# A change to a kernel

A Trainium2 kernel in raw Bass. Each change is traced through the code before it is run; then its result is given, and at the end why.

## The inputs

From the reference program:

~~~python
kernel_name = 'mk_gps_d1_gnn_r8_cc8d86'
~~~

The reference program's inputs, by name, type and shape:

~~~text
x: float32 [1250, 512]
src: int32 [41250]
dst: int32 [41250]
L0_gnn_lin_W: float32 [512, 512]
L0_gnn_lin_b: float32 [512]
L0_gnn_lin_a: float32 [512]
L0_gnn_conv_W1: float32 [2, 512, 512]
L0_gnn_conv_b1: float32 [2, 512]
L0_gnn_conv_a: float32 [2]
L0_gnn_conv_W2: float32 [2, 512, 512]
L0_gnn_conv_b2: float32 [2, 512]
L0_gnn_bn_gamma: float32 [2, 512]
L0_gnn_bn_beta: float32 [2, 512]
L0_mix_w_qkv: float32 [512, 1536]
L0_mix_w_out: float32 [512, 512]
L0_mix_b_out: float32 [512]
L0_mix_ln_scale: float32 [512]
L0_ffn_gfc1_w: float32 [512, 512]
L0_ffn_gfc1_b: float32 [512]
L0_ffn_gfc2_w: float32 [8, 512]
L0_ffn_gfc2_b: float32 [8]
L0_ffn_W1: float32 [256, 512]
L0_ffn_b1: float32 [256]
L0_ffn_W2: float32 [512, 256]
L0_ffn_b2: float32 [512]
L0_ffn_ln_g: float32 [512]
L0_ffn_ln_b: float32 [512]
L0_ffn_tv_W1: float32 [8, 256, 512]
L0_ffn_tv_b1: float32 [8, 256]
L0_ffn_tv_W2: float32 [8, 512, 256]
L0_ffn_tv_b2: float32 [8, 512]
L0_ffn_tv_ln_g: float32 [8, 512]
L0_ffn_tv_ln_b: float32 [8, 512]
~~~

## The kernel

This version passes the check below. Parts that the changes do not touch are left out, as marked.

~~~python
from contextlib import ExitStack
import concourse.bass as bass
from concourse import mybir
F32 = mybir.dt.float32
F16 = mybir.dt.float16
I32 = mybir.dt.int32
ALU = mybir.AluOpType
ACT = mybir.ActivationFunctionType
AX = mybir.AxisListType
N, D, H, F, E, L, EDGES = 1250, 512, 8, 256, 8, 2, 41250
DH = D // H
P = 125
T = N // P
P16 = P // 16 * 16
KB = D // 128
FB = F // 128
CH = 2 * P
J = N // CH
COLS = EDGES // P
WIN = 50
NWIN = N // WIN
NW = P
WC = 16
BAND = 8
SPAN = BAND * T
RUN = 4
KEYS = COLS + WC
WK = T * WIN
OH_S, OH_D = WC * 128, WC * SPAN
OHS = 2 * (OH_S + OH_D)
HT = T // 2
LN_EPS, BN_EPS, LN_MERGE = 1e-5, 1e-5, 0.03
F16_EXACT = 2048.0
LO_TILES = 8
TURN = {"xn": 0, "mix": HT, "bn": HT + 1, "x2": HT + 1 + 2 * L, "out": 2 * HT + 1 + 2 * L}
BN_PARTS = ((0, KB - 1), (KB - 1, KB))
S_X, S_W, S_H, S_K, S_Q, S_M = 16.0, 256.0, 1 / 16, 256.0, 1024.0, 256.0
S_XW = 1 / (S_X * S_W)
COL = {}
# ... lines 40 to 42 left out
NCOL = sum(n for _, n in COL.values())
WEIGHTS = ["lin", "k", "q", "v", "out", "up0", "down0", "up1", "down1", "gate"]
SLOTS = 3
PE_EXPERTS = 4
WINDOWS = {"k": 2, "v": 2, "mix": 1}
USES = {
# ... lines 49 to 57 left out
RING = {"n": 2, "t": 4, "x": 2, "y": 2}
BANKS_FROM = {"q": ("t", "k", 17), "agg0": ("n", "mix", 9), "ffn2": ("t", "ffn1", 9)}
def before(family, phase, who=None, high=False):
    total = 0
    for name, uses, by, hi in USES[family]:
        if name == phase:
            return total
        if (who is None or by == who) and (hi or not high):
            total += uses
    raise KeyError(phase)
def pool_scales(t):
    return t % 2 == 1 and t < T - 2
def entry(family, phase):
    return next(u for u in USES[family] if u[0] == phase)
def first_window(phase):
    at = 0
    for name, per in WINDOWS.items():
        if name == phase:
            return at
        at += per * J
    raise KeyError(phase)
DONE_EARLY = first_window("mix") * WIN // P
def window_list(phase, i, part=0, parts=1):
    n = WINDOWS.get(phase, 0)
    own = range(n * part // parts, n * (part + 1) // parts)
    first = first_window(phase) if n else 0
    return [(n * i + (first + c), (n * i + first + c if isinstance(i, int) else first + c) % 2) for c in own]
assert sum(WINDOWS.values()) * J == NWIN and J == HT
READER = {"lin": ("t", "lin"), "k": ("t", "k"), "q": ("n", "q"), "v": ("n", "v"), "out": ("n", "m"), "up0": ("t", "up0"),
          "down0": ("t", "down0"), "up1": ("t", "up1"), "down1": ("t", "down1"), "gate": ("t", "gate")}
def gps_block(nc, dram):
    with ExitStack() as ctx:
        def sb(name, shape, dt=F32):
            return ctx.enter_context(nc.sbuf_tensor(name, shape, dt))
        def sem(name):
            return ctx.enter_context(nc.semaphore(name))
        ps = ctx.enter_context(nc.psum_tensor("ps", [128, 8, 512], F32))
        def bank(family, slot):
            if family == "t":
                return ps[:, slot, 0:CH]
            return ps[:, {"n": 0, "x": 4, "y": 6}[family] + slot, :]
        x = sb("x", [P, T, D])
        r1 = sb("r1", [128, T * D])
        r2 = sb("r2", [128, T * D])
# ... lines 102 to 105 left out
        def nat32(r):
            return r[0:P].rearrange("p (t c) -> p t c", t=T)
        def nat16(r):
            return r[0:P].bitcast(F16).rearrange("p (h t c) -> p h t c", h=2, t=T)
        def tr32(r):
            return r[:, 0:KB * N].rearrange("p (k n) -> p k n", k=KB)
        def tr16(r, blocks=KB):
            return r[:, 0:blocks * N].bitcast(F16).rearrange("p (h k n) -> p h k n", h=2, k=blocks)
        xn_nat, xn_t = nat32(r5), tr16(r1)
# ... lines 115 to 124 left out
        stage = sb("stage", [128, KB * D])
        wm32 = stage[:, :].rearrange("p (w n) -> p w n", w=2)
        wslot = sb("wslot", [128, SLOTS, 2, KB, D], F16)
# ... lines 128 to 142 left out
        ident = sb("ident", [128, 128])
# ... lines 144 to 164 left out
        std = sb("std", [128, T])
        lin_minus = sb("lin_minus", [128, 2 * KB])
        eps = sb("eps", [128, 3])
        rstd = sb("rstd", [128, T])
# ... lines 169 to 184 left out
        gfc2 = sb("gfc2", [128, KB, E])
        ints = r2[0:P, 0:2 * COLS].bitcast(I32).rearrange("p (a c) -> p a c", a=2)
        heads_i = r2[0:P, 700:700 + COLS].bitcast(I32)
        heads_lt = r2[0:NWIN, 1100:1100 + COLS]
        iota_i = r2[0:P, 1500:1500 + WK + NWIN].bitcast(I32)
        src_tile = r2[0:P, 2200:2200 + COLS]
        first = r2[0:NWIN, 2800:2802]
        lin_neg = r2[:, 3000:3000 + KB * CH].rearrange("p (m n) -> p m n", m=KB)
        first_i = r2[0:NWIN, 2802:2803].bitcast(I32)
        def col(name, i=0, n=1):
            return cols[:, COL[name][0] + i:COL[name][0] + i + n]
        got_edges, got_cols, got_rows, got_w = sem("got_edges"), sem("got_cols"), sem("got_rows"), sem("got_w")
        got_x = [sem(f"got_x{i}") for i in range(HT)]
# ... lines 198 to 202 left out
        def sems(*names):
            return (sem(n) for n in names)
        w_scaled, w_high, w_split = sems("w_scaled", "w_high", "w_split")
        lin_high, lin_low, lin_neg_ready = sems("lin_high", "lin_low", "lin_neg_ready")
        consts, iotas = sems("consts", "iotas")
        dve_step, pool_step = sems("dve_step", "pool_step")
        firsts, firsts_row, window_ready = sems("firsts", "firsts_row", "window_ready")
# ... lines 210 to 213 left out
        var_ready, std_ready, norm_ready, ln_done = sems("var_ready", "std_ready", "norm_ready", "ln_done")
# ... lines 215 to 219 left out
        xb_ready, b2_added, scaled, out_ready, last_ready = sems("xb_ready", "b2_added", "scaled", "out_ready", "last_ready")
        def wait_full(eng, family, phase, i):
            eng.wait_ge(full[family], before(family, phase) + i + 1)
        def wait_high(eng, family, phase, i):
            eng.wait_ge(high[family], before(family, phase, high=True) + i + 1)
        def wait_done(eng, family, phase, n):
            who = entry(family, phase)[2]
            eng.wait_ge(free[family, who], RING[family] + before(family, phase, who) + n)
        def wait_bank(pe, family, phase, i, slot):
            names = [u[0] for u in USES[family]]
            _, _, who, _ = entry(family, phase)
            pe.wait_ge(free[family, who], before(family, phase, who) + i + 1)
            if names.index(phase):
                last, uses, by, _ = USES[family][names.index(phase) - 1]
                if by != who:
                    pe.wait_ge(free[family, by], before(family, last, by) + uses + slot + 1)
            if phase in BANKS_FROM and slot < 2:
                family, last, uses = BANKS_FROM[phase]
                wait_done(pe, family, last, uses + slot)
        def wait_slot(eng, i):
            if i >= SLOTS:
                family, phase = READER[WEIGHTS[i - SLOTS]]
                eng.wait_ge(full[family], before(family, phase) + entry(family, phase)[1])
        def weight(name):
            return wslot[:, WEIGHTS.index(name) % SLOTS]
        def wait_weight(pe, name):
            pe.wait_ge(w_split, WEIGHTS.index(name))
        def quarter(ap, m):
            return ap.rearrange("p (k n) -> p k n", k=KB)[:, :, m * 128:(m + 1) * 128]
        def load_x(queue, pair):
            for lo, hi in ((0, P16), (P16, P)):
                queue.dma_start(x[lo:hi, 2 * pair:2 * pair + 2, :], dram["x"][lo:hi, 2 * pair:2 * pair + 2, :]).then_inc(got_x[pair], 16)
        block = ctx.enter_context(nc.Block())
        @block.sync
        def _(sp):
            load_x(sp, 0)
            sp.dma_start(stage[:, :], dram["w_lin"]).then_inc(got_w, 16)
            load_x(sp, 2)
            sp.dma_start(cols[:, :], dram["cols"]).then_inc(got_cols, 16)
            load_x(sp, 4)
            for lo, hi in ((0, P16), (P16, P)):
                sp.dma_start(ints[lo:hi], dram["edges"][lo:hi]).then_inc(got_edges, 16)
                sp.dma_start(heads_i[lo:hi], dram["heads"][lo:hi]).then_inc(got_edges, 16)
            sp.dma_start(gfc2[:, :, :], dram["gfc2"]).then_inc(got_tvrow, 16)
            for i, name in enumerate(WEIGHTS[1:], 1):
                if i == 1:
                    sp.wait_ge(lin_low, KB)
                else:
                    sp.wait_ge(w_split, i - 1)
                sp.dma_start(stage[:, :], dram["w_" + name]).then_inc(got_w, 16)
                if i == 1:
                    for lo, hi in ((0, P16), (P16, P)):
                        sp.dma_start(rows[lo:hi, 0:2, :], dram["mix_rows"][lo:hi]).then_inc(got_rows, 16)
            sp.wait_ge(mixed, T)
            sp.dma_start(rows[:, :, :], dram["ln_rows"][:, 0:2]).then_inc(got_ln, 16)
            sp.wait_ge(adj_ready, 1)
            sp.dma_start(b2_row, dram["ln_rows"][:, 2]).then_inc(got_ln, 16)
            sp.wait_ge(w_split, len(WEIGHTS) - 1)
            sp.dma_start(stage[:, :], dram["w_ffn"]).then_inc(got_wm, 16)
            sp.wait_ge(full["t"], before("t", "gate"))
            sp.dma_start(tvrow, dram["tv_rows"]).then_inc(got_tvrow, 16)
            for w in range(2):
                sp.dma_start(tv[:, w], dram["tv"][:, w]).then_inc(got_tv, 16)
            for t in range(T):
                if t < T - 1:
                    sp.wait_ge(out_ready, t + 1)
                else:
                    sp.wait_ge(last_ready, 1)
                sp.dma_start(dram["out"][:, t, :], x2_nat[:, t, :]).then_inc(stored, 16)
            sp.wait_ge(stored, 16 * T)
        @block.tensor
        def _(pe):
# ... lines 292 to 298 left out
            def window(w, slot):
                pe.wait_ge(off_ready, w + 1)
                _, at = nc.values_load_multi_w_load_instructions(
                    offsets[0:1, slot, :], engines=[mybir.EngineType.PE], min_val=0, max_val=WK - SPAN,
                    skip_runtime_bounds_check_because="clamped to the window where they are made")
                pe.wait_ge(adj_freed, w + 1)
                nc.tensor.matmul(ps[:, 6 + slot, 0:WK], zeros[:, :], iota_mem[0:1, 0:WK], start=True, stop=False)
                pe.wait_ge(oh_ready, w + 1)
                for c in range(WC):
                    mm_ = nc.tensor.matmul(ps[:, 6 + slot, bass.ds(at[c], SPAN)], oh_s[:, slot, c, :], oh_d[:, slot, c, :],
                                           start=False, stop=(c == WC - 1))
                mm_.then_inc(adj_full, 1)
            def windows(phase, i, part=0, parts=1):
                for w, slot in window_list(phase, i, part, parts):
                    window(w, slot)
            def passes(out, stat_, mov, blocks, start=True, stop=True):
                n = 0
                for b in range(blocks):
                    for hs, hm in ((0, 0), (0, 1), (1, 0)):
                        last = nc.tensor.matmul(out, stat_(hs, b), mov(hm, b), start=start and n == 0,
                                                stop=stop and n == 3 * blocks - 1)
                        n += 1
                return last
            def product(phase, i, slot, w, m, mov, chunk):
                wait_bank(pe, "t", phase, i, slot)
                passes(bank("t", slot), lambda h, b: w[:, h, b, m * 128:(m + 1) * 128],
                       lambda h, b: mov[:, h, b, chunk], KB).then_inc(full["t"], 1)
            def product_chunk(phase, w, mov, j, chunk):
                for m in range(KB):
                    product(phase, KB * j + m, m, w, m, mov, chunk)
            def transposed(phase, w, mov, ready=None, chunks=J):
                with pe.Fori(0, chunks) as j:
                    if ready:
                        ready(j)
                    product_chunk(phase, w, mov, j, bass.ts(j, CH))
            def natural_tile(phase, mov, w, t):
                wait_bank(pe, "n", phase, t, t % 2)
                passes(bank("n", t % 2)[0:P, :], lambda h, b: mov[:, h, b, t * P:(t + 1) * P], lambda h, b: w[:, h, b, :], KB
                       ).then_inc(full["n"], 1)
            def natural(phase, mov, w, blocks=KB, ready=None):
                with pe.Fori(0, HT) as i:
                    if ready:
                        ready(i)
                    for c in range(2):
                        wait_bank(pe, "n", phase, 2 * i + c, c)
                        passes(bank("n", c)[0:P, :], lambda h, b: mov[:, h, b, bass.ts(2 * i + c, P)],
                               lambda h, b: w[:, h, b, :], blocks).then_inc(full["n"], 1)
            def flip_tile_to_t(family, phase, src, t):
                wait_bank(pe, family, phase, t, t % 2)
                for m in range(KB):
                    mm_ = nc.tensor.transpose(bank(family, t % 2)[:, m * P:(m + 1) * P],
                                              src[:, t, m * 128:(m + 1) * 128], ident[0:P, 0:P])
                mm_.then_inc(full[family], 1)
            def flip_tile_to_nat(family, phase, src, t, ready=None):
                wait_bank(pe, family, phase, t, t % 2)
                for m in range(KB):
                    if ready:
                        ready(m)
                    mm_ = nc.tensor.transpose(bank(family, t % 2)[0:P, m * 128:(m + 1) * 128],
                                              src[:, m, t * P:(t + 1) * P], ident[:, :])
                mm_.then_inc(full[family], 1)
            pe.wait_ge(consts, 1)
            for g in range(HT):
                for t in (2 * g, 2 * g + 1):
                    pe.wait_ge(ln_done, t + 1)
                    flip_tile_to_t("x", "xn", xn_nat, t)
                if g:
                    wait_done(pe, "x", "xn", 2 * g)
                    for m in range(KB):
                        pe.wait_ge(lin_low, m + 1)
                        product("lin", KB * (g - 1) + m, m, weight("lin"), m, xn_t, slice((g - 1) * CH, g * CH))
            pe.wait_ge(firsts, 1)
            nc.tensor.matmul(ps[0:1, 7, 0:NWIN], first[:, 1:2], ident[0:NWIN, 0:NWIN], start=True, stop=True).then_inc(firsts_row, 1)
            wait_done(pe, "x", "xn", T)
            product_chunk("lin", weight("lin"), xn_t, J - 1, slice((J - 1) * CH, N))
            wait_weight(pe, "k")
            for j in range(J):
                for m in range(KB):
                    product("k", KB * j + m, m, weight("k"), m, xn_t, slice(j * CH, (j + 1) * CH))
                    if KB * j + m:
                        windows("k", *divmod(KB * j + m - 1, KB), KB)
# ... lines 380 to 405 left out
            def flip_q(t):
                pe.wait_ge(q_soft, t + 1)
                flip_tile_to_t("x", "qt", q_nat, t)
# ... lines 409 to 427 left out
            def low_count(h):
                return lo_a[:, h] if h < LO_TILES else lo_b[:, h - LO_TILES]
            def add_tiles(m, tiles, counts, chunk, start=False, stop=False):
                for h in tiles:
                    for p in range(2):
                        last = nc.tensor.matmul(bank("t", m), gnn_nat[:, p, h, m * 128:(m + 1) * 128], counts(h)[:, chunk],
                                                start=(start and h == 0 and p == 0), stop=(stop and h == tiles[-1] and p == 1))
                return last
            def first_sums(blocks):
                for m in blocks:
                    wait_bank(pe, "t", "agg0", m, m)
                    add_tiles(m, range(T - 1), lambda h: adj[:, h], slice(0, CH), start=True)
# ... lines 440 to 462 left out
                def chunk_sums(j, chunk, tiles):
                    for m in range(KB):
                        if len(tiles) == T:
                            wait_bank(pe, "t", phase, KB * j + m, m)
                        last = add_tiles(m, tiles, lambda h: adj[:, h], chunk, start=True, stop=not general)
                        if general:
                            last = add_tiles(m, range(T), low_count, chunk, stop=True)
                        last.then_inc(full["t"], 1)
# ... lines 471 to 523 left out
            pe.wait_ge(g_vec, 1)
            nc.tensor.matmul(ps[0:P, 7, :], grow[:, :], tvrow[:, 2, :], start=True, stop=True).then_inc(b2_sum, 1)
            pe.wait_ge(got_tv, 32)
            for k in range(PE_EXPERTS):
# ... lines 528 to 535 left out
                    product("ffn1", J * m + j, (J * m + j) % 4, w1m, m, x2_t, slice(j * CH, (j + 1) * CH))
            pe.wait_ge(wm_split, FB + 2)
            natural("ffn2", hid_t, w2m, blocks=FB, ready=lambda i: pe.wait_ge(tmp_free, KB + 2 * KB * J + J + i + 1))
        @block.scalar
        def _(act):
            nc.scalar.preload_act_table(ACT.Sqrt)
            for pair in (1, 3):
                load_x(act, pair)
            def split_weight(name):
                i = WEIGHTS.index(name)
                act.wait_ge(w_scaled, i)
                wait_slot(act, i)
                nc.scalar.activation(wslot[:, i % SLOTS, 0].rearrange("p k n -> p (k n)"), stage[:, :], ACT.Copy
                                     ).then_inc(w_high, 1)
            def windows(phase, i, part=0, parts=1):
                for w, slot in window_list(phase, i, part, parts):
                    act.wait_ge(adj_full, w + 3)
                    nc.scalar.activation(adj[:, :, bass.ts(w, WIN)], ps[0:P, 6 + slot, 0:WK].rearrange("p (d h) -> p h d", h=T),
                                         ACT.Copy, accum_out=adj_sum[:, bass.ds(w, 1)]).then_inc(adj_freed, 1)
            def deviations(lo, hi, turn, rows_=P, scaled=0):
                act.wait_ge(var_ready, turn + 1)
                nc.scalar.activation(std[0:rows_, lo:hi], mv[0:rows_, lo:hi, 1], ACT.Sqrt,
                                     bias=eps[0:rows_, scaled:scaled + 1], scale=S_X ** -2 if scaled == 1 else 1.0
                                     ).then_inc(std_ready, 1)
            def high_tile_nat(family, phase, dst, scale, t, slot):
                wait_full(act, family, phase, t)
                nc.scalar.activation(dst[:, 0, t, :], bank(family, slot)[0:P, :], ACT.Copy, scale=scale
                                     ).then_inc(high[family], 1)
            def normalize(dst, src, t):
                nc.scalar.activation(dst[:, t, :], src[:, t, :], ACT.Identity, bias=shift[0:P, t:t + 1],
                                     scale=rstd[0:P, t:t + 1]).then_inc(ln_done, 1)
            def high_tile_t(phase, dst, t, scale=1.0):
                wait_full(act, "x", phase, t)
                nc.scalar.activation(dst[:, 0, :, t * P:(t + 1) * P],
                                     bank("x", t % 2)[:, 0:KB * P].rearrange("p (k n) -> p k n", k=KB), ACT.Copy,
                                     scale=scale).then_inc(high["x"], 1)
            def high_lin(m):
                act.wait_ge(got_w, 16)
                nc.scalar.activation(quarter(wslot[:, 0, 0].rearrange("p k n -> p (k n)"), m), quarter(stage[:, :], m), ACT.Copy,
                                     scale=S_W).then_inc(lin_high, 1)
            def lin_chunk(j):
                chunk = slice(j * CH, (j + 1) * CH)
                for m in range(KB):
                    wait_full(act, "t", "lin", KB * j + m)
                    if j:
                        act.wait_ge(lin_out, KB * (j - 1) + m + 1)
                    nc.scalar.activation(lin_neg[:, m, :], bank("t", m), ACT.Relu, bias=lin_minus[:, m:m + 1], scale=-S_XW)
                    nc.scalar.activation(gnn_t[:, m, chunk], bank("t", m), ACT.Relu, bias=col("lin_b", m), scale=S_XW
                                         ).then_inc(free["t", "act"], 1)
            act.wait_ge(consts, 1)
            deviations(0, 2, TURN["xn"], scaled=1)
            high_lin(0)
            deviations(2, 4, TURN["xn"] + 1, scaled=1)
            high_tile_t("xn", xn_t, 0)
            high_lin(1)
            high_tile_t("xn", xn_t, 1)
            high_lin(2)
            high_lin(3)
            for g in range(1, HT):
                if g + 1 < HT:
                    deviations(2 * g + 2, 2 * g + 4, TURN["xn"] + g + 1, scaled=1)
                for t in (2 * g, 2 * g + 1):
                    high_tile_t("xn", xn_t, t)
                if g == 1:
                    act.wait_ge(got_cols, 16)
                    act.wait_ge(lin_neg_ready, 1)
                if g == HT - 1:
                    nc.scalar.preload_act_table(ACT.Exp)
                lin_chunk(g - 1)
            lin_chunk(HT - 1)
            split_weight("q")
            with act.Fori(0, J) as j:
                for m in range(KB):
                    windows("k", j, m, KB)
                    if m % 2 == 0:
                        high_tile_nat("x", "x0", gnn_nat, S_X, 2 * j + m // 2, m // 2)
# ... lines 612 to 658 left out
            def prelu(phase, turn, dst, bias):
                def product(i, m):
                    wait_full(act, "t", phase, i + m)
                    act.wait_ge(tmp_free, i + (turn + m + 1))
                    nc.scalar.activation(act_tmp[:, m, :], bank("t", m), ACT.Identity, bias=bias(m), scale=1 / S_W
                                         ).then_inc(free["t", "act"], 1)
                def top(j, m):
                    act.wait_ge(prelu_out, KB * j + (turn + m + 1))
                    nc.scalar.activation(dst[:, 0, m, bass.ts(j, CH)], act_tmp[:, m, :], ACT.Copy).then_inc(hid_high, 1)
                with act.Fori(0, J) as j:
                    for m in range(KB):
                        product(KB * j, m)
                        if m:
                            top(j, m - 1)
                    top(j, KB - 1)
            def hidden(i):
                m, j = divmod(i, J)
                wait_full(act, "t", "ffn1", i)
                act.wait_ge(tmp_free, 2 * KB * J + i + 1)
                for out in (hid_t[:, 0, m, j * CH:(j + 1) * CH], act_tmp[:, i % KB, :]):
                    last = nc.scalar.activation(out, bank("t", i % KB), ACT.Relu, bias=b1m[:, m:m + 1], scale=1 / S_W)
                last.then_inc(free["t", "act"], 1)
            def relu_chunk(layer, chunk, lo=0, hi=KB):
                for m in range(lo, hi):
                    nc.scalar.activation(gnn_t[:, m, chunk], gnn_t[:, m, chunk], ACT.Relu, bias=bn_shift[:, m:m + 1],
                                         scale=bn_scale[:, m:m + 1]).then_inc(layer_out, 1)
            for layer in range(L):
                def high_sums(i, chunk):
                    for m in range(KB):
                        wait_full(act, "t", f"agg{layer}", i + m)
                        nc.scalar.activation(h_t[:, 0, m, chunk], bank("t", m), ACT.Copy, scale=S_H / S_X
                                             ).then_inc(high["t"], 1)
# ... lines 691 to 705 left out
                def down_out(i, m, chunk):
                    wait_full(act, "t", f"down{layer}", i + m)
                    nc.scalar.activation(gnn_t[:, m, chunk], bank("t", m), ACT.Identity,
                                         bias=col("b2", KB * layer + m), scale=1 / (S_W * S_H)).then_inc(free["t", "act"], 1)
# ... lines 710 to 729 left out
            def gate_chunk(j):
                for m in range(KB):
                    wait_full(act, "t", "gate", KB * j + m)
                    nc.scalar.activation(bank("t", m), bank("t", m), ACT.Relu, bias=col("gfc1_b", m), scale=S_XW,
                                         accum_out=gsum[:, m, j:j + 1]).then_inc(free["t", "act"], 1)
# ... lines 735 to 771 left out
        def _(dve):
            steps = [0]
            def then(ins):
                ins.then_inc(dve_step, 1)
                steps[0] += 1
                dve.wait_ge(dve_step, steps[0])
            def first_column(w):
                return dve.value_load(window_at[0:1, w:w + 1], min_val=0, max_val=COLS)
# ... lines 780 to 803 left out
            def low(out, src, hi, scale=1.0):
                if isinstance(scale, float) and scale == 1.0:
                    return nc.vector.tensor_tensor(out, src, hi, ALU.subtract)
                return nc.vector.scalar_tensor_tensor(out, src, scale, hi, ALU.mult, ALU.subtract)
            def low_tile_nat(family, phase, dst, scale, t, slot):
                wait_high(dve, family, phase, t)
                low(dst[:, 1, t, :], bank(family, slot)[0:P, :], dst[:, 0, t, :], scale).then_inc(free[family, "dve"], 1)
            def aggregate(lo, hi):
                for t_ in range(lo, hi):
                    last = nc.vector.bn_aggr(mv[0:P, t_, :], stat[0:P, 6 * t_:6 * t_ + 6])
                last.then_inc(var_ready, 1)
            def normalizer(lo, hi, turn):
                dve.wait_ge(std_ready, turn + 1)
                then(nc.vector.reciprocal(rstd[0:P, lo:hi], std[0:P, lo:hi]))
                nc.vector.scalar_tensor_tensor(shift[0:P, lo:hi], mv[0:P, lo:hi, 0], -1.0, rstd[0:P, lo:hi], ALU.mult,
                                               ALU.mult).then_inc(norm_ready, 1)
            def pair_statistics(src, g):
                for t in (2 * g, 2 * g + 1):
                    last = nc.vector.bn_stats(stat[0:P, 6 * t:6 * t + 6], src[:, t, :])
                then(last)
                aggregate(2 * g, 2 * g + 2)
            def low_tile_t(phase, dst, t, scale=1.0):
                wait_high(dve, "x", phase, t)
                tile = slice(t * P, (t + 1) * P)
                low(dst[:, 1, :, tile], bank("x", t % 2)[:, 0:KB * P].rearrange("p (k n) -> p k n", k=KB), dst[:, 0, :, tile],
                    scale).then_inc(free["x", "dve"], 1)
            def high_weight(name):
                i = WEIGHTS.index(name)
                dve.wait_ge(w_scaled, i)
                wait_slot(dve, i)
                nc.vector.tensor_copy(wslot[:, i % SLOTS, 0].rearrange("p k n -> p (k n)"), stage[:, :]).then_inc(w_high, 1)
            def deviation_of(g):
                dve.wait_ge(got_x[g], 32)
                pair_statistics(x, g)
                dve.wait_ge(std_ready, TURN["xn"] + g + 1)
                nc.vector.reciprocal(rstd[0:P, 2 * g:2 * g + 2], std[0:P, 2 * g:2 * g + 2]).then_inc(norm_ready, 1)
            def low_lin(m):
                dve.wait_ge(lin_high, m + 1)
                low(quarter(wslot[:, 0, 1].rearrange("p k n -> p (k n)"), m), quarter(stage[:, :], m),
                    quarter(wslot[:, 0, 0].rearrange("p k n -> p (k n)"), m), S_W).then_inc(lin_low, 1)
            def lin_chunk(j):
                chunk = slice(j * CH, (j + 1) * CH)
                for m in range(KB):
                    wait_done(dve, "t", "lin", KB * j + m + 1)
                    nc.vector.scalar_tensor_tensor(gnn_t[:, m, chunk], lin_neg[:, m, :], lin_minus[:, KB + m:KB + m + 1],
                                                   gnn_t[:, m, chunk], ALU.mult, ALU.add).then_inc(lin_out, 1)
            deviation_of(0)
            deviation_of(1)
            low_lin(0)
            low_tile_t("xn", xn_t, 0)
            low_lin(1)
            low_tile_t("xn", xn_t, 1)
            low_lin(2)
            low_lin(3)
            dve.wait_ge(got_cols, 16)
            nc.vector.tensor_scalar(lin_minus[:, :], cols[:, COL["lin_b"][0]:COL["lin_a"][0] + KB], -1.0, None, ALU.mult
                                    ).then_inc(lin_neg_ready, 1)
            dve.wait_ge(lin_neg_ready, 1)
            deviation_of(2)
            low_tile_t("xn", xn_t, 2)
            low_tile_t("xn", xn_t, 3)
            deviation_of(3)
            lin_chunk(0)
            low_tile_t("xn", xn_t, 4)
            low_tile_t("xn", xn_t, 5)
            deviation_of(4)
            lin_chunk(1)
            low_tile_t("xn", xn_t, 6)
            low_tile_t("xn", xn_t, 7)
            high_weight("k")
            def prelu(phase, base, src, neg, alpha, done):
                with dve.Fori(0, J) as j:
                    for m in range(0, KB, 2):
                        for q in (m, m + 1):
                            wait_done(dve, "t", phase, KB * j + q + 1)
                            nc.vector.tensor_scalar(neg[:, q, :], src(q, j), 0.0, alpha(q), ALU.min, ALU.mult
                                                    ).then_inc(dve_step, 1)
                        for q in (m, m + 1):
                            dve.wait_ge(dve_step, KB * j + (base + q + 1))
                            nc.vector.scalar_tensor_tensor(src(q, j), src(q, j), 0.0, neg[:, q, :], ALU.max, ALU.add
                                                           ).then_inc(done, 1)
                steps[0] += KB * J
            dve.wait_ge(got_edges, 64)
            then(nc.vector.tensor_scalar(src_tile, ints[:, 0, :], float(P), None, ALU.is_ge))
            for h in range(2, T):
                then(nc.vector.scalar_tensor_tensor(src_tile, ints[:, 0, :], float(P * h), src_tile, ALU.is_ge, ALU.add))
            dve.wait_ge(iotas, 1)
            nc.vector.scalar_tensor_tensor(keys[:, 0:COLS], ints[:, 1, :], float(T), src_tile, ALU.mult, ALU.add)
            nc.vector.scalar_tensor_tensor(sources[:, 0:COLS, :], src_tile.unsqueeze(2).to_broadcast([P, COLS, RUN]), -float(P),
                                           ints[:, 0, :].unsqueeze(2).to_broadcast([P, COLS, RUN]), ALU.mult, ALU.add)
            lin_chunk(2)
            low_tile_t("xn", xn_t, 8)
            low_tile_t("xn", xn_t, 9)
            nc.vector.tensor_copy(iota_mem[:, 0:WK], iota_i[:, 0:WK])
            nc.vector.tensor_copy(win_key[:, :], iota_i[:, WK:])
            nc.vector.tensor_scalar(heads[:, 0:COLS], heads_i, float(T), None, ALU.mult)
            then(nc.vector.tensor_copy(first[:, 0:1], first_i))
            then(nc.vector.tensor_scalar(heads_lt, heads[0:NWIN, 0:COLS], first[:, 0:1], None, ALU.is_lt, ALU.add, accum_out=first[:, 1:2]))
            nc.vector.tensor_scalar(first[:, 1:2], first[:, 1:2], -1.0, 0.0, ALU.add, ALU.max).then_inc(firsts, 1)
            lin_chunk(3)
            dve.wait_ge(firsts_row, 1)
            nc.vector.tensor_copy(window_at[:, :], ps[0:1, 7, 0:NWIN]).then_inc(window_ready, 1)
            dve.wait_ge(window_ready, 1)
            column.append(first_column(0))
# ... lines 908 to 916 left out
            wait_done(dve, "t", "k", 20)
            nc.vector.tensor_reduce(kneg[:, :], kmax[:, :, :], AX.X, ALU.max, negate=True).then_inc(k_max, 1)
            def heads_of(ap):
                return ap.rearrange("p (h d) -> p h d", h=H)
            def per_head(ap):
                return ap.unsqueeze(2).to_broadcast([P, H, DH])
            for i in range(HT + 1):
# ... lines 924 to 930 left out
                for t_ in (2 * i, 2 * i + 1) if i < HT else ():
                    dve.wait_ge(q_exp, t_ + 1)
                    then(nc.vector.tensor_reduce(qsum[:, t_, :], heads_of(q_nat[:, t_, :]), AX.X, ALU.add))
                    nc.vector.reciprocal(qsum[:, t_, :], qsum[:, t_, :]).then_inc(q_rec, 1)
            for t in range(T):
                windows("v", t // 2, t % 2, 2)
                low_tile_nat("n", "v", v_nat, 1 / S_W, t, t % 2)
            dve.wait_ge(k_exp, KB)
            nc.vector.reciprocal(krec[:, :], ksum[:, :]).then_inc(k_max, 1)
            dve.wait_ge(k_max, 2)
            for b in range(2):
# ... lines 942 to 953 left out
            def add_self(lo, hi):
                for h in range(lo, hi):
                    diagonal = adj[:, h, h * P:(h + 1) * P]
                    last = nc.vector.tensor_tensor(diagonal, diagonal, ident[0:P, 0:P], ALU.add)
                return last
# ... lines 959 to 1010 left out
                def mix_statistics(m):
                    tiles = range(m * T // KB, (m + 1) * T // KB)
                    for t in tiles:
                        ins = nc.vector.bn_stats(stat[0:P, 6 * t:6 * t + 6], mix_nat[:, t, :])
                    if m == KB - 1:
                        then(ins)
                def low_sums(i, chunk, between=lambda m: None):
                    for m in range(KB):
                        wait_high(dve, "t", f"agg{layer}", i + m)
                        low(h_t[:, 1, m, chunk], bank("t", m), h_t[:, 0, m, chunk], S_H / S_X).then_inc(free["t", "dve"], 1)
                        between(m)
# ... lines 1022 to 1092 left out
            def merge(total, task, experts=E):
                halves = [(total[:, k:k + n], lambda e, k=k, n=n: task(e)[:, k:k + n])
                          for n in [total.shape[1] // 2] for k in (0, n)]
                for e in range(experts):
                    for h, (out, part) in enumerate(halves):
                        if e:
                            dve.wait_ge(merged, half_done[0] + 2 * e + h - 1)
                        nc.vector.scalar_tensor_tensor(out, part(e), gcol[:, e:e + 1], out, ALU.mult, ALU.add).then_inc(merged, 1)
                half_done[0] += 2 * experts
                dve.wait_ge(merged, half_done[0])
            def w1_part(ap, part):
                return ap.rearrange("p (k f) -> p k f", k=KB)[:, :, part * 128:(part + 1) * 128]
# ... lines 1105 to 1118 left out
            def rows_of(ap):
                return ap.rearrange("p (k n) -> p k n", k=2)
# ... lines 1121 to 1130 left out
            for g in range(HT + 1):
                if g < HT:
                    for t in (2 * g, 2 * g + 1):
                        wait_full(dve, "n", "ffn2", t)
                        dve.wait_ge(b2_added, t + 1)
                        nc.vector.scalar_tensor_tensor(x2_nat[:, t, :], bank("n", t % 2)[0:P, :], S_XW * S_X, x2_nat[:, t, :],
                                                       ALU.mult, ALU.add).then_inc(free["n", "dve"], 1)
                    wait_done(dve, "n", "ffn2", 2 * g + 2)
                    pair_statistics(x2_nat, g)
                if g:
                    for t in (2 * g - 2, 2 * g - 1):
                        if not pool_scales(t):
                            dve.wait_ge(ln_done, 3 * T + t + 1)
                            nc.vector.tensor_tensor(x2_nat[:, t, :], x2_nat[:, t, :], rows[:, 0, :], ALU.mult).then_inc(scaled, 1)
                if g < HT:
                    normalizer(2 * g, 2 * g + 2, TURN["out"] + g)
            dve.wait_ge(scaled, sum(not pool_scales(t) for t in range(T)))
            dve.wait_ge(xb_ready, T)
            nc.vector.tensor_tensor(x2_nat[:, T - 1, :], x2_nat[:, T - 1, :], x[:, T - 1, :], ALU.add).then_inc(last_ready, 1)
        @block.gpsimd
        def _(pool):
            steps = [0]
            def then(ins):
                ins.then_inc(pool_step, 1)
                steps[0] += 1
                pool.wait_ge(pool_step, steps[0])
# ... lines 1157 to 1169 left out
            nc.gpsimd.iota(first_i, pattern=[[0, 1]], base=0, channel_multiplier=WK).then_inc(iotas, 1)
            def normalize(g):
                pool.wait_ge(norm_ready, TURN["xn"] + g + 1)
                for t in (2 * g, 2 * g + 1):
                    nc.gpsimd.tensor_scalar(xn_nat[:, t, :], x[:, t, :], mv[0:P, t, 0:1], rstd[0:P, t:t + 1], ALU.subtract, ALU.mult
                                            ).then_inc(ln_done, 1)
            def split_weight(name):
                i = WEIGHTS.index(name)
                pool.wait_ge(got_w, 16 * (i + 1))
                nc.gpsimd.tensor_scalar(stage[:, :], stage[:, :], S_W, 1.0, ALU.mult, ALU.mult).then_inc(w_scaled, 1)
                pool.wait_ge(w_high, i)
                nc.gpsimd.tensor_tensor(wslot[:, i % SLOTS, 1].rearrange("p k n -> p (k n)"), stage[:, :],
                                        wslot[:, i % SLOTS, 0].rearrange("p k n -> p (k n)"), ALU.subtract).then_inc(w_split, 1)
            for g in range(HT):
                normalize(g)
            nc.gpsimd.memset(ctx16[:, :, :, :], 0.0).then_inc(consts, 1)
            for name in ("k", "q", "v"):
                split_weight(name)
            with pool.Fori(0, T) as t_:
                pool.wait_ge(q_rec, t_ + 1)
                tile = q_nat[:, bass.ds(t_, 1), :].rearrange("p o (h d) -> p (o h) d", h=H)
                nc.gpsimd.tensor_tensor(tile, tile, qsum[:, bass.ds(t_, 1), :].rearrange("p o h -> p (o h)").unsqueeze(2)
                                        .to_broadcast([P, H, DH]), ALU.mult).then_inc(q_soft, 1)
            for name in ("out", "up0", "down0"):
                split_weight(name)
            base = steps[0]
            with pool.Fori(0, T) as t_:
                pool.wait_ge(ln_done, T + t_ + 1)
                tile = mix_nat[:, t_, :]
                nc.gpsimd.tensor_tensor(tile, tile, rows[:, 1, :], ALU.mult).then_inc(pool_step, 1)
                pool.wait_ge(pool_step, t_ + (base + 1))
                nc.gpsimd.tensor_tensor(x[:, t_, :], x[:, t_, :], tile, ALU.add).then_inc(mixed, 1)
            steps[0] += T
            def low_prelu(layer):
                with pool.Fori(0, J) as j:
                    for m in range(KB):
                        pool.wait_ge(hid_high, KB * j + (KB * J * layer + m + 1))
                        nc.gpsimd.tensor_tensor(a_t[:, 1, m, bass.ts(j, CH)], act_tmp[:, m, :], a_t[:, 0, m, bass.ts(j, CH)],
                                                ALU.subtract).then_inc(tmp_free, 1)
# ... lines 1209 to 1215 left out
            def add_ln_b(t):
                nc.gpsimd.tensor_tensor(x[:, t, :], x[:, t, :], rows[:, 1, :], ALU.add).then_inc(xb_ready, 1)
            def add_b2(t):
                nc.gpsimd.tensor_tensor(x2_nat[:, t, :], x2_nat[:, t, :], b2_row, ALU.add).then_inc(b2_added, 1)
            def low_hidden(i):
                m, j = divmod(i, J)
                chunk = slice(j * CH, (j + 1) * CH)
                wait_done(pool, "t", "ffn1", i + 1)
                nc.gpsimd.tensor_tensor(hid_t[:, 1, m, chunk], act_tmp[:, i % KB, :], hid_t[:, 0, m, chunk], ALU.subtract
                                        ).then_inc(tmp_free, 1)
# ... lines 1226 to 1244 left out
def kernel(**inputs):
# ... lines 1246 to 1248 left out
    def arr(name):
        return np.asarray(inputs[name])
    def blocks(w):
        return np.ascontiguousarray(w.reshape(-1, 128, w.shape[-1]).transpose(1, 0, 2).reshape(128, -1))
    def columns(v):
        return v.reshape(-1, 128).T
    def spread(v, n):
        return np.broadcast_to(v, (n,) + v.shape)
# ... lines 1257 to 1284 left out
    dram = {n: nc.dram_tensor("in_" + n, a.shape, mybir.dt.from_np(a.dtype), kind="ExternalInput").ap()
            for n, a in arrays.items()}
    dram["out"] = nc.dram_tensor("out_0", (P, T, D), F32, kind="ExternalOutput").ap()
# ... lines 1288 to 1291 left out
~~~

## The check

Each version is built for the chip and then run in the instruction-level simulator with its race detector on. The run must end, and the outputs must be finite and agree with the reference within bounds. A version can fail by a data race, a semaphore race, a deadlock, NaN or inf, wrong values, a read of memory that it has not written, or a refusal by the build. The simulator fills memory that was never written with NaN and refuses most reads of bytes that still belong to an earlier tile.

## Change 1, to the kernel above

~~~diff
--- before.py
+++ after.py
@@ -12,6 +12,7 @@
 P = 125
 T = N // P
 P16 = P // 16 * 16
+POOL_NORM = 2
 KB = D // 128
 FB = F // 128
 CH = 2 * P
@@ -188,6 +189,7 @@
         heads_lt = r2[0:NWIN, 1100:1100 + COLS]
         iota_i = r2[0:P, 1500:1500 + WK + NWIN].bitcast(I32)
         src_tile = r2[0:P, 2200:2200 + COLS]
+        tile_i = r2[0:P, 4100:4100 + COLS].bitcast(I32)
         first = r2[0:NWIN, 2800:2802]
         lin_neg = r2[:, 3000:3000 + KB * CH].rearrange("p (m n) -> p m n", m=KB)
         first_i = r2[0:NWIN, 2802:2803].bitcast(I32)
@@ -254,8 +256,10 @@
         def _(sp):
             load_x(sp, 0)
             sp.dma_start(stage[:, :], dram["w_lin"]).then_inc(got_w, 16)
+            load_x(sp, 1)
             load_x(sp, 2)
             sp.dma_start(cols[:, :], dram["cols"]).then_inc(got_cols, 16)
+            load_x(sp, 3)
             load_x(sp, 4)
             for lo, hi in ((0, P16), (P16, P)):
                 sp.dma_start(ints[lo:hi], dram["edges"][lo:hi]).then_inc(got_edges, 16)
@@ -358,19 +362,22 @@
                                               src[:, m, t * P:(t + 1) * P], ident[:, :])
                 mm_.then_inc(full[family], 1)
             pe.wait_ge(consts, 1)
-            for g in range(HT):
+            def flip_pair(g):
                 for t in (2 * g, 2 * g + 1):
                     pe.wait_ge(ln_done, t + 1)
                     flip_tile_to_t("x", "xn", xn_nat, t)
-                if g:
-                    wait_done(pe, "x", "xn", 2 * g)
-                    for m in range(KB):
-                        pe.wait_ge(lin_low, m + 1)
-                        product("lin", KB * (g - 1) + m, m, weight("lin"), m, xn_t, slice((g - 1) * CH, g * CH))
-            pe.wait_ge(firsts, 1)
-            nc.tensor.matmul(ps[0:1, 7, 0:NWIN], first[:, 1:2], ident[0:NWIN, 0:NWIN], start=True, stop=True).then_inc(firsts_row, 1)
-            wait_done(pe, "x", "xn", T)
-            product_chunk("lin", weight("lin"), xn_t, J - 1, slice((J - 1) * CH, N))
+            flip_pair(0)
+            for j in range(J):
+                wait_done(pe, "x", "xn", 2 * j + 2)
+                for m in range(KB):
+                    pe.wait_ge(lin_low, m + 1)
+                    product("lin", KB * j + m, m, weight("lin"), m, xn_t, slice(j * CH, (j + 1) * CH))
+                    if m == 2 and j + 1 < J:
+                        flip_pair(j + 1)
+                    if m == 2 and j + 1 == J:
+                        pe.wait_ge(firsts, 1)
+                        nc.tensor.matmul(ps[0:1, 7, 0:NWIN], first[:, 1:2], ident[0:NWIN, 0:NWIN], start=True, stop=True
+                                         ).then_inc(firsts_row, 1)
             wait_weight(pe, "k")
             for j in range(J):
                 for m in range(KB):
@@ -539,8 +546,6 @@
         @block.scalar
         def _(act):
             nc.scalar.preload_act_table(ACT.Sqrt)
-            for pair in (1, 3):
-                load_x(act, pair)
             def split_weight(name):
                 i = WEIGHTS.index(name)
                 act.wait_ge(w_scaled, i)
@@ -573,36 +578,39 @@
                 act.wait_ge(got_w, 16)
                 nc.scalar.activation(quarter(wslot[:, 0, 0].rearrange("p k n -> p (k n)"), m), quarter(stage[:, :], m), ACT.Copy,
                                      scale=S_W).then_inc(lin_high, 1)
-            def lin_chunk(j):
+            def lin_blocks(j, blocks):
                 chunk = slice(j * CH, (j + 1) * CH)
-                for m in range(KB):
+                for m in blocks:
                     wait_full(act, "t", "lin", KB * j + m)
                     if j:
                         act.wait_ge(lin_out, KB * (j - 1) + m + 1)
                     nc.scalar.activation(lin_neg[:, m, :], bank("t", m), ACT.Relu, bias=lin_minus[:, m:m + 1], scale=-S_XW)
                     nc.scalar.activation(gnn_t[:, m, chunk], bank("t", m), ACT.Relu, bias=col("lin_b", m), scale=S_XW
                                          ).then_inc(free["t", "act"], 1)
+            def normalize_pair(g):
+                act.wait_ge(norm_ready, TURN["xn"] + g + 1)
+                for t in (2 * g, 2 * g + 1):
+                    normalize(xn_nat, x, t)
             act.wait_ge(consts, 1)
             deviations(0, 2, TURN["xn"], scaled=1)
-            high_lin(0)
+            normalize_pair(0)
+            for t in range(2):
+                high_tile_t("xn", xn_t, t)
+            for m in range(1, KB):
+                high_lin(m)
             deviations(2, 4, TURN["xn"] + 1, scaled=1)
-            high_tile_t("xn", xn_t, 0)
-            high_lin(1)
-            high_tile_t("xn", xn_t, 1)
-            high_lin(2)
-            high_lin(3)
-            for g in range(1, HT):
-                if g + 1 < HT:
-                    deviations(2 * g + 2, 2 * g + 4, TURN["xn"] + g + 1, scaled=1)
-                for t in (2 * g, 2 * g + 1):
-                    high_tile_t("xn", xn_t, t)
-                if g == 1:
-                    act.wait_ge(got_cols, 16)
-                    act.wait_ge(lin_neg_ready, 1)
-                if g == HT - 1:
+            normalize_pair(1)
+            act.wait_ge(lin_neg_ready, 1)
+            for j in range(J):
+                lin_blocks(j, (0, 1))
+                if j + 2 < HT:
+                    deviations(2 * j + 4, 2 * j + 6, TURN["xn"] + j + 2, scaled=1)
+                if j + 1 < HT:
+                    for t in (2 * j + 2, 2 * j + 3):
+                        high_tile_t("xn", xn_t, t)
+                lin_blocks(j, (2, 3))
+                if j == J - 2:
                     nc.scalar.preload_act_table(ACT.Exp)
-                lin_chunk(g - 1)
-            lin_chunk(HT - 1)
             split_weight("q")
             with act.Fori(0, J) as j:
                 for m in range(KB):
@@ -835,8 +843,19 @@
             def deviation_of(g):
                 dve.wait_ge(got_x[g], 32)
                 pair_statistics(x, g)
-                dve.wait_ge(std_ready, TURN["xn"] + g + 1)
-                nc.vector.reciprocal(rstd[0:P, 2 * g:2 * g + 2], std[0:P, 2 * g:2 * g + 2]).then_inc(norm_ready, 1)
+            def reciprocal_of(g):
+                if g < POOL_NORM:
+                    normalizer(2 * g, 2 * g + 2, TURN["xn"] + g)
+                else:
+                    dve.wait_ge(std_ready, TURN["xn"] + g + 1)
+                    nc.vector.reciprocal(rstd[0:P, 2 * g:2 * g + 2], std[0:P, 2 * g:2 * g + 2]).then_inc(norm_ready, 1)
+            def high_lin(m):
+                dve.wait_ge(got_w, 16)
+                nc.vector.tensor_scalar(quarter(wslot[:, 0, 0].rearrange("p k n -> p (k n)"), m), quarter(stage[:, :], m),
+                                        S_W, None, ALU.mult).then_inc(lin_high, 1)
+            def low_pair(g):
+                for t in (2 * g, 2 * g + 1):
+                    low_tile_t("xn", xn_t, t)
             def low_lin(m):
                 dve.wait_ge(lin_high, m + 1)
                 low(quarter(wslot[:, 0, 1].rearrange("p k n -> p (k n)"), m), quarter(stage[:, :], m),
@@ -848,11 +867,13 @@
                     nc.vector.scalar_tensor_tensor(gnn_t[:, m, chunk], lin_neg[:, m, :], lin_minus[:, KB + m:KB + m + 1],
                                                    gnn_t[:, m, chunk], ALU.mult, ALU.add).then_inc(lin_out, 1)
             deviation_of(0)
+            reciprocal_of(0)
+            high_lin(0)
+            low_lin(0)
+            low_pair(0)
             deviation_of(1)
-            low_lin(0)
-            low_tile_t("xn", xn_t, 0)
             low_lin(1)
-            low_tile_t("xn", xn_t, 1)
+            reciprocal_of(1)
             low_lin(2)
             low_lin(3)
             dve.wait_ge(got_cols, 16)
@@ -860,17 +881,17 @@
                                     ).then_inc(lin_neg_ready, 1)
             dve.wait_ge(lin_neg_ready, 1)
             deviation_of(2)
-            low_tile_t("xn", xn_t, 2)
-            low_tile_t("xn", xn_t, 3)
+            low_pair(1)
+            reciprocal_of(2)
             deviation_of(3)
             lin_chunk(0)
-            low_tile_t("xn", xn_t, 4)
-            low_tile_t("xn", xn_t, 5)
+            reciprocal_of(3)
+            low_pair(2)
             deviation_of(4)
             lin_chunk(1)
-            low_tile_t("xn", xn_t, 6)
-            low_tile_t("xn", xn_t, 7)
+            reciprocal_of(4)
             high_weight("k")
+            low_pair(3)
             def prelu(phase, base, src, neg, alpha, done):
                 with dve.Fori(0, J) as j:
                     for m in range(0, KB, 2):
@@ -884,16 +905,15 @@
                                                            ).then_inc(done, 1)
                 steps[0] += KB * J
             dve.wait_ge(got_edges, 64)
-            then(nc.vector.tensor_scalar(src_tile, ints[:, 0, :], float(P), None, ALU.is_ge))
-            for h in range(2, T):
-                then(nc.vector.scalar_tensor_tensor(src_tile, ints[:, 0, :], float(P * h), src_tile, ALU.is_ge, ALU.add))
+            then(nc.vector.tensor_scalar(tile_i, ints[:, 0, :], 1 / P, -0.496, ALU.mult, ALU.add))
+            then(nc.vector.scalar_tensor_tensor(src_tile, tile_i, -float(P), ints[:, 0, :], ALU.mult, ALU.add))
+            then(nc.vector.scalar_tensor_tensor(src_tile, src_tile, float(P), tile_i, ALU.is_ge, ALU.add))
             dve.wait_ge(iotas, 1)
             nc.vector.scalar_tensor_tensor(keys[:, 0:COLS], ints[:, 1, :], float(T), src_tile, ALU.mult, ALU.add)
             nc.vector.scalar_tensor_tensor(sources[:, 0:COLS, :], src_tile.unsqueeze(2).to_broadcast([P, COLS, RUN]), -float(P),
                                            ints[:, 0, :].unsqueeze(2).to_broadcast([P, COLS, RUN]), ALU.mult, ALU.add)
             lin_chunk(2)
-            low_tile_t("xn", xn_t, 8)
-            low_tile_t("xn", xn_t, 9)
+            low_pair(4)
             nc.vector.tensor_copy(iota_mem[:, 0:WK], iota_i[:, 0:WK])
             nc.vector.tensor_copy(win_key[:, :], iota_i[:, WK:])
             nc.vector.tensor_scalar(heads[:, 0:COLS], heads_i, float(T), None, ALU.mult)
@@ -1180,7 +1200,7 @@
                 pool.wait_ge(w_high, i)
                 nc.gpsimd.tensor_tensor(wslot[:, i % SLOTS, 1].rearrange("p k n -> p (k n)"), stage[:, :],
                                         wslot[:, i % SLOTS, 0].rearrange("p k n -> p (k n)"), ALU.subtract).then_inc(w_split, 1)
-            for g in range(HT):
+            for g in range(POOL_NORM, HT):
                 normalize(g)
             nc.gpsimd.memset(ctx16[:, :, :, :], 0.0).then_inc(consts, 1)
             for name in ("k", "q", "v"):
~~~

### Trace

1. Hunks in order.
 - `POOL_NORM = 2`: a constant.
 - `tile_i`: r2 columns 4100:4430, int32.
 - SP loads x pairs 1 and 3; the ACT loads go.
 - PE: `flip_pair`, with "lin" products interleaved (x banks 4 and 5, t banks 0 to 3); the `firsts` matmul moves into j=4.
 - ACT: `lin_blocks`, and `normalize_pair` for pairs 0 and 1 (`ln_done`); `high_lin` now only for m=1..3; the `got_cols` wait goes.
 - DVE: `reciprocal_of`, its own `high_lin(0)` (increments `lin_high`), `low_pair`, a new order, and src_tile in three steps.
 - Pool normalizes pairs 2 to 4.

2. Space and aliasing of `tile_i`. lin_neg spans 3000 + 4*250 = 4000, and r2 has 5120 columns. The printed r2 views end below 4100, so it is disjoint from them. No tensor is added.

3. Does the new src_tile value hold? With s = 125k + r, the first operation gives k + r/125 - 0.496. Rounding to nearest gives k for r=0 (k-0.496) and r=124 (k+0.496), a margin of 0.004. Under truncation, r=0 and k≥1 gives k-1. The remainder s - 125*tile is then 125, and `ALU.is_ge` with 125.0 adds the missing one. Each step is wrapped in `then`, so its result has landed before the next reads it. Both roundings end at k.

4. x loads. Each pair still makes two increments of 16, and DVE waits `got_x[g]` at 32. One queue replaces two; no waiter uses a partial count.

5. Statistics and scale for pair 0. `deviation_of(0)` raises var_ready to 1, ACT's `deviations(0, 2...)` raises std_ready to 1, and `normalizer(0, 2, 0)` waits for it. Inside, `then(reciprocal)` lands rstd before shift reads it. The shift operation raises norm_ready, which `normalize_pair(0)` awaits. Its result x*rstd - mean*rstd equals the Pool form. x is covered through the same chain, since DVE waited got_x.

6. Is `ln_done` shared safely between ACT (1 to 4) and Pool (5 to 10)? Pool's first normalize waits norm_ready 3, from `reciprocal_of(2)`, which waits std_ready 3. That is raised by ACT's `deviations(4, 6)`, queued after its normalizes of tiles 0 to 3. The Trainium skill, on PSUM, calls the ScalarE queue strict FIFO, but issue order alone does not prove completion. Further support: by then ACT has also passed `high_tile_t` for 0 and 1, which used ln_done 1 and 2. For tile 3, `reciprocal_of(2)` follows `low_pair(1)`. That waits the high halves of tiles 2 and 3, which need PE's flips, which waited `ln_done` 3 and 4. Only ACT could supply those. So Pool's increments are ordered after all four.

7. Is `lin_high` shared as safely? Increments are now DVE `high_lin(0)` and ACT `high_lin(1)`, `(2)`, `(3)`. The first wait is in DVE `low_lin(0)`: `dve.wait_ge(lin_high, m + 1)` with value 1. The question is whether ACT's m=1 can raise it first.
 - ACT path: norm_ready 1, normalizes 0 and 1, `high_tile_t` 0 and 1, then `act.wait_ge(got_w, 16)`.
 - DVE path: norm_ready 1 raised by the shift, then `dve.wait_ge(got_w, 16)`, `high_lin(0)`.
 The two engines part at norm_ready 1. The high tiles wait only `full["x"]` 1 and 2, from PE flips that wait consts, ln_done 1 and 2 and the bank counts. These two fill both ring slots for the first time, and `wait_done`'s `RING[family] +` term shows the free counts start at the ring size. No step on that path waits DVE's `high_lin(0)`: `lin_low` and `low_pair(0)` come afterwards. If w_lin arrives late, both engines leave the same `got_w` together.

8. Consequence of step 7. `lin_high` can become 1 by ACT's block 1 while DVE's block 0 write is still in flight. `low_lin(0)` then reads `wslot[:, 0, 0]` block 0 behind a wait that did not cover its producer. Does same-queue order close it? The Trainium skill's VectorE page warns that consecutive VectorE operations without a semaphore are not a safe read-after-write, so it does not. In the usual timing DVE may well win, but no line orders it. In the old code every increment came from ACT in block order. Later waits for 2 to 4 come after it; value 4 needs all four increments.

9. Deadlock, by running the order. PE j=0 needs lin_low 1 (before low_pair(0)), then 2 and 3. flip_pair(1) needs ln_done 3 and 4, from norm_ready 2 by `reciprocal_of(1)`, whose std_ready 2 follows ACT's high_lin 1 to 3. None of those wait on PE's later work. Middle, j=2: flip_pair(3) needs Pool's pair 3, norm_ready 4, raised after lin_chunk(0). Last, j=4: `firsts` is raised by DVE after low_pair(4) and before lin_chunk(3). low_pair(4) needs ACT's high tiles at j=3, fed by flip_pair(4) at j=3, m=2. ACT's j=4 blocks wait lin_out 13 and up from lin_chunk(3), which needs only ACT's j=3. `high_weight("k")` waits w_scaled, from Pool after norm_ready 5, already raised by `reciprocal_of(4)`. No cycle appears; lin_chunk(4) lies in left-out lines.

10. Removed `got_cols` wait on ACT: `lin_neg_ready` comes after DVE's own got_cols wait, so cols is covered. The stage reload waits `lin_low` KB, after all high and low reads. PSUM: products use banks 0 to 3, flips 4 and 5, the row matmul 7; reuse is counted by `wait_bank`.

11. Weighing: arithmetic, aliases, `ln_done` and progress all hold. The one open place is `lin_high`, fed by two unordered engines with a wait at 1 that either can meet. The race detector should report this as a semaphore race, ahead of any wrong value.

Verdict before the run: it fails with a semaphore race (chance of passing: 17 in 100).

### Result

The version failed with a semaphore race.

~~~text
SemaphoreRace: Activation (I-7760) increments semaphore 133:lin_high from 1 to 2 and is not ordered after DVE (I-8817)'s wait for it >= 1, which can be met by DVE (I-8815) (incremented it to 1) and also by this update: on hardware the wait may pass after either.
~~~

## Why change 1 failed

Another version passed the same check. Against the failing version:

~~~diff
--- before.py
+++ after.py
@@ -851,13 +851,14 @@
                     nc.vector.reciprocal(rstd[0:P, 2 * g:2 * g + 2], std[0:P, 2 * g:2 * g + 2]).then_inc(norm_ready, 1)
             def high_lin(m):
                 dve.wait_ge(got_w, 16)
-                nc.vector.tensor_scalar(quarter(wslot[:, 0, 0].rearrange("p k n -> p (k n)"), m), quarter(stage[:, :], m),
-                                        S_W, None, ALU.mult).then_inc(lin_high, 1)
+                then(nc.vector.tensor_scalar(quarter(wslot[:, 0, 0].rearrange("p k n -> p (k n)"), m), quarter(stage[:, :], m),
+                                             S_W, None, ALU.mult))
             def low_pair(g):
                 for t in (2 * g, 2 * g + 1):
                     low_tile_t("xn", xn_t, t)
             def low_lin(m):
-                dve.wait_ge(lin_high, m + 1)
+                if m:
+                    dve.wait_ge(lin_high, m)
                 low(quarter(wslot[:, 0, 1].rearrange("p k n -> p (k n)"), m), quarter(stage[:, :], m),
                     quarter(wslot[:, 0, 0].rearrange("p k n -> p (k n)"), m), S_W).then_inc(lin_low, 1)
             def lin_chunk(j):
@@ -890,7 +891,6 @@
             deviation_of(4)
             lin_chunk(1)
             reciprocal_of(4)
-            high_weight("k")
             low_pair(3)
             def prelu(phase, base, src, neg, alpha, done):
                 with dve.Fori(0, J) as j:
@@ -914,6 +914,7 @@
                                            ints[:, 0, :].unsqueeze(2).to_broadcast([P, COLS, RUN]), ALU.mult, ALU.add)
             lin_chunk(2)
             low_pair(4)
+            high_weight("k")
             nc.vector.tensor_copy(iota_mem[:, 0:WK], iota_i[:, 0:WK])
             nc.vector.tensor_copy(win_key[:, :], iota_i[:, WK:])
             nc.vector.tensor_scalar(heads[:, 0:COLS], heads_i, float(T), None, ALU.mult)
~~~

`lin_high` gained a second producer. DVE's new `high_lin(0)` increments it, and ACT still increments it in `for m in range(1, KB): high_lin(m)`. DVE's `low_lin(0)` waits `dve.wait_ge(lin_high, m + 1)`, so for 1.

Both engines go on from the first `norm_ready`. ACT normalizes, copies two high tiles and splits block 1. DVE splits block 0. Nothing makes ACT's increment follow DVE's wait or DVE's own increment. In the run DVE (I-8815) made it 1 and ACT (I-7760) made it 2. Either could have met the wait of I-8817, likely the one in `low_lin(0)`. The rule behind the message: a later increment that can also meet a wait must be ordered after that wait or after the increments that the wait counts.

The repair puts block 0 under `then(...)`, DVE's own counter, and leaves `lin_high` to ACT. `low_lin` waits for m, and the m-th ACT increment is block m. This cures the fault. Moving `high_weight("k")` does not bear on it.

A chip could be harmed: if ACT came first, `low_lin(0)` could read block 0 before `high_lin(0)` had landed. The Trainium skill's VectorE page says a same-engine read-after-write without a semaphore can read stale data. That order was not run.

The trace in hindsight. The real cause was reached. Step 7 decided it by following both engines from `norm_ready` 1 to their first `lin_high` increments, and step 8 drew the consequence, including that DVE would usually win; the 1 to 2 in the message agrees.

Step 7 inferred the starting free counts from the `RING[family]` term, and step 9 left lin_chunk(4) to unprinted lines. The passing version keeps the new `src_tile` arithmetic, `tile_i`, the `ln_done` split and the PE interleaving, so the simulator settles those doubts. Step 9's finding on the early `high_weight("k")` is not settled, because the passing version moves that call. No second fault was named.

To carry over. When part of a loop moves to another engine but keeps its semaphore, check each wait below the full count: an increment from the other engine may meet it in place of the intended producer. Queue order on VectorE does not cover the read that follows.
